# A change to a kernel

A Trainium2 kernel in Tile for eight cores. Each change is traced through the code before it is run; then its result is given, and at the end why.

## The inputs

From the reference program:

~~~python
kernel_name = 'mk_adaln_d1_jaxref_r4_9a39cb'
~~~

The reference program's inputs, by name, type and shape, before any split over the cores:

~~~text
L0_attn_x: bfloat16 [2, 1024, 1024]
L0_attn_wq: bfloat16 [1024, 1024]
L0_attn_wk: bfloat16 [1024, 1024]
L0_attn_wv: bfloat16 [1024, 1024]
L0_attn_wo: bfloat16 [1024, 1024]
L0_ffn_W_base: bfloat16 [1024, 1024]
L0_ffn_b_base: bfloat16 [1024]
L0_ffn_W_gate: bfloat16 [8, 1024]
L0_ffn_W_thr: bfloat16 [1024]
L0_ffn_b_thr: bfloat16 [1]
L0_ffn_A_w: bfloat16 [8, 16, 1024]
L0_ffn_B_w: bfloat16 [8, 1024, 16]
L0_c: bfloat16 [2, 1024]
L0_wmod: bfloat16 [1024, 6144]
~~~

## The kernel

This version passes the check below.

~~~python
import ml_dtypes
import numpy as np
import concourse.bass as bass
from concourse import mybir
from concourse.libnrt import (
    PhysicalAddress,
    get_dma_mask_from_physical,
    logical_to_physical_core_id,
)
from concourse.kernels.custom_comms.mesh import (
    tile_mesh_allgather_device,
    tile_mesh_alltoall_device,
)
F32 = mybir.dt.float32
F16 = mybir.dt.float16
BF16 = mybir.dt.bfloat16
AF = mybir.ActivationFunctionType
OP = mybir.AluOpType
AX = mybir.AxisListType
GROUPS = [list(range(8))]
P = 128
SYNC = mybir.DependencyInfo(mybir.DependencyClass.Sync, mybir.DependencyReason.DATA)
NOSYNC = mybir.DependencyInfo(mybir.DependencyClass.NoSync, mybir.DependencyReason.DATA)
NEG = -1.0e30
SCALE = 1.0 / float(np.sqrt(32.0))
def input_shard_spec():
    col4 = (None, ("core_a", "core_b"))
    return {
        "L0_attn_wq": col4,
        "L0_attn_wk": col4,
        "L0_attn_wv": col4,
        "L0_ffn_W_base": (("core_a", "core_b", "hbm"), None),
        "L0_ffn_B_w": (None, ("core_a", "core_b", "hbm"), None),
    }
def _tables():
    inv = 1.0 / 10000.0 ** (np.arange(0, 32, 2).astype(np.float32) / 32.0)
    f = np.outer(np.arange(1024), inv).astype(np.float32)
    j = np.arange(P) % 32
    cosT = np.cos(f)[:, j // 2].T
    sinT = np.sin(f)[:, j // 2].T * np.where(j % 2 == 0, -1.0, 1.0)[:, None]
    perm = np.zeros((P, P))
    perm[np.arange(P) ^ 1, np.arange(P)] = 1.0
    cs = np.concatenate([cosT, sinT], axis=1).astype(np.float16)
    ip = np.concatenate([np.eye(P), perm], axis=1).astype(np.float16)
    k = np.arange(P)
    causal = np.concatenate(
        [
            np.where(k[None, :] > k[:, None], NEG, 0.0),
            np.where(k[:, None] > k[None, :], NEG, 0.0),
        ],
        axis=1,
    ).astype(ml_dtypes.bfloat16)
    sel = np.zeros((P, 8, 3), np.float32)
    for c in range(8):
        sel[:, c, c % 2] = 1.0
        sel[:, c, 2] = c // 4
    sel = sel.reshape(P, 24)
    return cs, ip, causal, sel
def kernel(tc, ins, outs):
    nc = tc.nc
    x = ins["L0_attn_x"]
    wq, wk, wv, wo = (ins["L0_attn_" + n] for n in ("wq", "wk", "wv", "wo"))
    wmod, cin = ins["L0_wmod"], ins["L0_c"]
    W_base, b_base = ins["L0_ffn_W_base"], ins["L0_ffn_b_base"]
    W_gate, W_thr, b_thr = ins["L0_ffn_W_gate"], ins["L0_ffn_W_thr"], ins["L0_ffn_b_thr"]
    A_w, B_w = ins["L0_ffn_A_w"], ins["L0_ffn_B_w"]
    out = outs[0]
    cs_np, ip_np, causal_np, sel_np = _tables()
    cs_d = nc.inline_tensor(cs_np, name="cs_tab")
    ip_d = nc.inline_tensor(ip_np, name="ip_tab")
    causal_d = nc.inline_tensor(causal_np, name="causal_tab")
    sel_d = nc.inline_tensor(sel_np, name="sel_tab")
    pid = nc.sync.partition_id()
    with (
        tc.tile_pool(name="const", bufs=1) as cp,
        tc.tile_pool(name="work", bufs=2) as wp,
        tc.tile_pool(name="ps", bufs=1, space=bass.MemoryType.PSUM) as pp,
    ):
        nc.scalar.preload_act_table_set("natural_log_exp_and_others")
        NB = {"S": 2, "T": 3, "O": 1, "pj": 2}
        def psum(shape, dt, name, tag):
            return pp.tile(shape, dt, name=name, tag=tag, bufs=NB[tag])
        csm = cp.tile([16, P], BF16, name="csm")
        nc.sync.dma_start(out=csm[:], in_=cin[:, :].rearrange("b (k p) -> (b k) p", p=P))
        sel = cp.tile([P, 3], F32, name="sel")
        nc.scalar.dma_start(out=sel[:], in_=sel_d[:, bass.ds(nc.scalar.snap(nc.scalar.partition_id() * 3), 3)])
        ip = cp.tile([P, 256], F16, name="ip")
        nc.scalar.dma_start(out=ip[:], in_=ip_d[:, :])
        ident, perm = ip[:, 0:128], ip[:, 128:256]
        wmA = cp.tile([P, 8, 256], BF16, name="wmA")
        nc.sync.dma_start(
            out=wmA[:],
            in_=wmod[:, bass.ds(pid * 256, 256)].rearrange("(k p) n -> p k n", p=P),
        )
        xt_all = cp.tile([P, 8, 1024], BF16, name="xt_all", tag="xog")
        xt = []
        xa = x[:, :, :].flatten_outer_dims()
        arow = nc.sync.snap((pid * 1024) & 1024)
        for i in range(8):
            xt.append(xt_all[:, i, :])
        def load_x(i):
            nc.sync.dma_start(out=xt[i], in_=xa[bass.ds(arow + i * P, P), :])
        for i in range(4):
            load_x(i)
        ones1 = cp.tile([1, P], BF16, name="ones1")
        nc.vector.memset(ones1[:], 1.0)
        eps = cp.tile([P, 1], F32, name="eps")
        nc.vector.memset(eps[:], 1e-5)
        QZ = [[[cp.tile([P, 512], F16, name=f"qz{h}{e}{s}") for s in range(2)] for e in range(2)] for h in range(2)]
        KZ = [[[cp.tile([P, 512], F16, name=f"kz{h}{g}{s}") for s in range(2)] for g in range(4)] for h in range(2)]
        MROW = [32, 0, 96, 64]
        for s in range(2):
            for h in range(2):
                for g in range(4):
                    nc.vector.memset(KZ[h][g][s][:], 0.0)
        def kz_ones(s):
            for h in range(2):
                for g in range(4):
                    nc.gpsimd.memset(KZ[h][g][s][MROW[g] : MROW[g] + 1, :], 1.0)
        mx = [cp.tile([P, 4, P], F16, name=f"mx{i}") for i in range(2)]
        V = [cp.tile([P, 8, 33], F16, name=f"V{k}") for k in range(8)]
        kz_ones(0)
        c32 = cp.tile([16, P], F32, name="c32")
        nc.scalar.activation(c32[:], csm[:], AF.Exp, scale=-1.0)
        nc.scalar.activation(c32[:], c32[:], AF.Ln, bias=1.0)
        nc.scalar.activation(c32[:], c32[:], AF.Exp, scale=-1.0)
        c16s = cp.tile([16, P], F16, name="c16s")
        nc.vector.tensor_tensor(c16s[:], c32[:], csm[:], OP.mult)
        psc = psum([P, 16], F16, "psc", "pj")
        nc.tensor.transpose(psc[:], c16s[:], ident[:16, :16])
        cT = cp.tile([P, 2, 8], F16, name="cT")
        nc.vector.tensor_copy(cT[:], psc[:].rearrange("p (b k) -> p b k", b=2))
        def mod_cols(w, ps):
            for blk in range(2):
                for k in range(8):
                    nc.tensor.matmul(
                        ps[:, blk, :], lhsT=w[:, k, blk * P : (blk + 1) * P], rhs=cT[:, :, k],
                        start=blk == 0 and k == 0, stop=blk == 1 and k == 7,
                    )
        psA = psum([P, 2, 2], F32, "psA", "pj")
        mod_cols(wmA, psA)
        colA = cp.tile([P, 2, 2], F32, name="colA")
        nc.vector.tensor_scalar(colA[:], psA[:], sel[:, 2:3], None, OP.add)
        allA = cp.tile([P, 16, 2], F32, name="allA")
        tile_mesh_allgather_device(
            tc, allA[:].rearrange("p (r k) b -> p r (k b)", r=8), colA[:].rearrange("p k b -> p (k b)"),
            "R p f -> S p R f", replica_groups=GROUPS,
        )
        nc.vector.tensor_copy(xt[4][0:1, 0:1], colA[0:1, 0, 0:1])
        w3 = {}
        w3["k"] = cp.tile([P, 8, 256], BF16, name="wk", tag="wkt")
        load_x(4)
        nc.sync.dma_start(out=w3["k"][:], in_=wk[:, :].rearrange("(k p) n -> p k n", p=P))
        for i in range(5, 8):
            load_x(i)
        for n, w in (("q", wq),):
            w3[n] = cp.tile([P, 8, 256], BF16, name="w" + n, tag="w" + n + "t")
            nc.sync.dma_start(out=w3[n][:], in_=w[:, :].rearrange("(k p) n -> p k n", p=P))
        cs = cp.tile([P, 2048], F16, name="cs")
        nc.sync.dma_start(out=cs[:], in_=cs_d[:, :])
        w3["v"] = cp.tile([P, 8, 256], BF16, name="wv", tag="wvt")
        nc.sync.dma_start(out=w3["v"][:], in_=wv[:, :].rearrange("(k p) n -> p k n", p=P))
        causal = cp.tile([P, 256], BF16, name="causal")
        nc.sync.dma_start(out=causal[:], in_=causal_d[:, :])
        wbp = cp.tile([P, 1024], BF16, name="wbp")
        nc.sync.dma_start(out=wbp[:], in_=W_base[:, :])
        bwp = cp.tile([P, 8, 16], BF16, name="bwp")
        nc.sync.dma_start(out=bwp[:], in_=B_w[:, :, :].rearrange("e o r -> o e r"))
        wmB = cp.tile([P, 8, 512], BF16, name="wmB", tag="wmg")
        for c0, w_, src in ((0, 256, pid * 256 + 3072), (256, 128, pid * 128 + 2048), (384, 128, pid * 128 + 5120)):
            nc.sync.dma_start(
                out=wmB[:, :, c0 : c0 + w_],
                in_=wmod[:, bass.ds(src, w_)].rearrange("(k p) n -> p k n", p=P),
            )
        awp = cp.tile([P, 1024], BF16, name="awp")
        nc.sync.dma_start(out=awp[:], in_=A_w[:, :, :].rearrange("e r d -> (e r) d"))
        gt9 = cp.tile([9, 1024], BF16, name="gt9")
        nc.sync.dma_start(out=gt9[0:8, :], in_=W_gate[:, :])
        nc.sync.dma_start(out=gt9[8:9, :], in_=W_thr[:].unsqueeze(0))
        bthr = cp.tile([P, 1], BF16, name="bthr")
        nc.sync.dma_start(out=bthr[:], in_=b_thr[:].unsqueeze(0).broadcast_to([P, 1]))
        bb = cp.tile([1, 1024], BF16, name="bb")
        nc.sync.dma_start(out=bb[:], in_=b_base[:].unsqueeze(0))
        xres = []
        for t in range(2):
            r = cp.tile([P, 1024], BF16, name=f"xres{t}")
            for b in range(2):
                nc.sync.dma_start(
                    out=r[b * 64 : (b + 1) * 64, :],
                    in_=x[b, bass.ds(pid * 64 + t * 512, 64), :],
                )
            xres.append(r)
        identb = cp.tile([P, P], BF16, name="identb")
        nc.vector.tensor_copy(identb[:], ident)
        ident32 = cp.tile([P, P], F32, name="ident32")
        nc.gpsimd.tensor_copy(ident32[:], ident)
        def ln_stats(src, n, tag):
            mv = wp.tile([P, n, 2], F32, name="mv" + tag, tag="mv" + tag)
            for i in range(n):
                st = wp.tile([P, 2, 6], F32, name="st", tag="st", bufs=4)
                for h in range(2):
                    nc.vector.bn_stats(st[:, h, :], src[i][:, h * 512 : (h + 1) * 512])
                nc.vector.bn_aggr(mv[:, i, :], st[:].rearrange("p a b -> p (a b)"))
            rs = wp.tile([P, n], F32, name="rs" + tag, tag="rs" + tag)
            nc.scalar.activation(rs[:], mv[:, :, 1], AF.Ln, bias=eps[:])
            nc.scalar.activation(rs[:], rs[:], AF.Exp, scale=-0.5)
            return mv, rs
        xh_all = cp.tile([P, 8, 1024], F16, name="xh_all", tag="xhwo")
        hT = [[cp.tile([P, 512], F16, name=f"hT{k}_{s}") for s in range(2)] for k in range(8)]
        def ln1(half):
            mv, rs = ln_stats(xt[half * 4 : half * 4 + 4], 4, "a")
            for i in range(4):
                nc.vector.tensor_scalar(
                    xh_all[:, half * 4 + i, :], xt[half * 4 + i], mv[:, i, 0:1], rs[:, i : i + 1],
                    OP.subtract, OP.mult,
                )
        def ln1_T(half, tags):
            res = []
            for kk in range(4):
                pst = psum([P, 2, 512], F16, "pst", tags[kk])
                for j in range(2):
                    for i in range(4):
                        nc.tensor.transpose(
                            pst[:, j, i * P : (i + 1) * P],
                            xh_all[:, half * 4 + i, (kk * 2 + j) * P : (kk * 2 + j + 1) * P], ident,
                        )
                res.append(pst)
            return res
        def ln1_evac(half, ps):
            for k in range(8):
                src, dst = ps[k // 2][:, k % 2, :], hT[k][half][:]
                if (k // 2) % 2 == 0:
                    nc.scalar.activation(
                        dst, src, AF.Identity, bias=modA[:, k : k + 1], scale=modA[:, 8 + k : 9 + k]
                    )
                else:
                    last = nc.vector.tensor_scalar(
                        dst, src, modA[:, 8 + k : 9 + k], modA[:, k : k + 1], OP.mult, OP.add
                    )
            return last.ins
        kz_ones(1)
        for k in range(8):
            nc.gpsimd.memset(V[k][:, :, 32:33], 1.0)
        for i in range(2):
            nc.gpsimd.memset(mx[i][:], 0.0)
        ln1(0)
        t0 = ln1_T(0, ["S", "S", "T", "T"])
        modA = cp.tile([P, 16], F32, name="modA")
        nc.vector.tensor_scalar(modA[:], allA[:, :, 0], sel[:, 0:1], None, OP.mult)
        nc.vector.scalar_tensor_tensor(modA[:], allA[:, :, 1], sel[:, 1:2], modA[:], OP.mult, OP.add)
        evac0 = ln1_evac(0, t0)
        lastP = [None]
        def qkv_half(s, hgs, tags, do_v, parts="kq"):
            tl = slice(s * 512, (s + 1) * 512)
            tsin = slice(1024 + s * 512, 1536 + s * 512)
            nt = [0]
            def tag():
                nt[0] += 1
                return tags[nt[0] % len(tags)]
            for hg in hgs:
                r16s = {}
                for n in parts:
                    ps = psum([P, 512], F32, "psq", tag())
                    for k in range(8):
                        nc.tensor.matmul(
                            ps[:], lhsT=w3[n][:, k, hg * P : (hg + 1) * P], rhs=hT[k][s][:],
                            start=k == 0, stop=k == 7,
                        )
                        if k % 4 == 3:
                            yield
                    r16 = wp.tile([P, 512], F16, name="r16", tag="r16", bufs=3)
                    nc.scalar.copy(r16[:], ps[:])
                    r16s[n] = r16
                for n in parts:
                    r16 = r16s[n]
                    ps2 = psum([P, 512], F32, "psr", tag())
                    nc.tensor.matmul(ps2[:], lhsT=perm, rhs=r16[:], start=True, stop=True)
                    t1 = wp.tile([P, 512], F16, name="t1", tag="t1", bufs=2)
                    lastP[0] = nc.gpsimd.tensor_tensor(t1[:], r16[:], cs[:, tl], OP.mult).ins
                    t2 = wp.tile([P, 512], F16, name="t2", tag="t2", bufs=2)
                    nc.vector.tensor_tensor(t2[:], ps2[:], cs[:, tsin], OP.mult)
                    if n == "q":
                        for e in range(2):
                            nc.vector.tensor_tensor(QZ[hg][e][s][:], t1[:], t2[:], OP.add)
                        for g in range(4):
                            nc.gpsimd.memset(QZ[hg][g % 2][s][MROW[g] : MROW[g] + 1, :], 0.0)
                    else:
                        for g in range(4):
                            rs_ = slice(32 * g, 32 * g + 32)
                            nc.vector.tensor_tensor(KZ[hg][g][s][rs_, :], t1[rs_, :], t2[rs_, :], OP.add)
                    yield
            if do_v:
                for i in range(4):
                    kt = s * 4 + i
                    ps = psum([P, 256], F32, "psv", tag())
                    for k in range(8):
                        nc.tensor.matmul(
                            ps[:], lhsT=hT[k][s][:, i * P : (i + 1) * P], rhs=w3["v"][:, k, :],
                            start=k == 0, stop=k == 7,
                        )
                    nc.scalar.copy(V[kt][:, :, 0:32], ps[:].rearrange("p (h d) -> p h d", h=8))
                    yield
        lastT, chained = [None], [False]
        def link(i):
            if chained[0]:
                if lastT[0] is not None:
                    tc.add_manual_dep(i.ins, lastT[0].name, NOSYNC, reason="issue order")
                lastT[0] = i.ins
            return i
        def tmm(*a, **k):
            return link(nc.tensor.matmul(*a, **k))
        def ttr(*a, **k):
            return link(nc.tensor.transpose(*a, **k))
        lastA = [None]
        lastS = [None]
        units = [(qb, hg, e) for qb in (0, 1) for hg in range(2) for e in range(2)]
        otok = [cp.tile([P, 4, 256], F16, name=f"otok{t}") for t in range(2)]
        osend = [[cp.tile([P, 8, 64], F16, name=f"osend{t}{h}") for h in range(2)] for t in range(2)]
        def max_tiles(u):
            qb, hg, e = units[u]
            npart = qb + 1
            pm = wp.tile([P, 4, 2, 2], F32, name="pm", tag="pm", bufs=2)
            m = mx[u % 2]
            c0 = MROW[e]
            for qi in range(4):
                for part in range(npart):
                    diag = part == npart - 1
                    n = (qi + 1) * P if diag else 512
                    for i in range(2):
                        g = e + 2 * i
                        pss = psum([P, 512], F32, "pss", "S")
                        lastA[0] = lastS[0] = tmm(
                            pss[:, :n], lhsT=QZ[hg][e][qb][:, qi * P : (qi + 1) * P],
                            rhs=KZ[hg][g][part][:, :n], start=True, stop=not diag,
                        ).ins
                        if diag:
                            tmm(
                                pss[:, n - P : n], lhsT=identb[:], rhs=causal[:, 0:P], start=False, stop=True
                            )
                        nc.vector.tensor_reduce(
                            pm[:, qi, i, part : part + 1] if npart > 1 else m[:, qi, MROW[g] : MROW[g] + 1],
                            pss[:, :n], AX.X, OP.max, negate=True,
                        )
                        yield
            if npart > 1:
                nc.vector.tensor_tensor(
                    m[:, :, c0 : c0 + 65 : 64], pm[:, :, :, 0], pm[:, :, :, 1], OP.min
                )
        def max_rows(u):
            qb, hg, e = units[u]
            other = 2 - 2 * e
            psm = psum([P, 512], F16, "psm", "S")
            for qi in range(4):
                ttr(psm[:, qi * P : (qi + 1) * P], mx[u % 2][:, qi, :], ident)
            for i in range(2):
                r = MROW[e + 2 * i]
                if u == 7 and i:
                    nc.vector.tensor_copy(QZ[hg][e][qb][r : r + 1, :], psm[r : r + 1, :])
                else:
                    nc.scalar.copy(QZ[hg][e][qb][r : r + 1, :], psm[r : r + 1, :])
        def exp_tiles(u):
            qb, hg, e = units[u]
            nk = qb * 4 + 4
            psO = psum([P, 4, 2, 33], F32, "psO", "O")
            pend = []
            def av(kt, pt):
                d = max(kt - qb * 4, 0)
                for qi in range(d, 4):
                    for i in range(2):
                        tmm(
                            psO[:, qi, i, :], lhsT=pt[:, i, qi * P : (qi + 1) * P],
                            rhs=V[kt][:, hg * 4 + e + 2 * i, :],
                            start=kt == 0 and qi == 0 and i == 0,
                            stop=kt == nk - 1 and qi == 3 and i == 1,
                        )
            for kt in range(nk):
                d = kt - qb * 4
                lo = max(d, 0) * P
                pt = wp.tile([P, 2, 512], F16, name="pt", tag="pt", bufs=4)
                for i in range(2):
                    g = e + 2 * i
                    pT = psum([P, 512], F32, "pT", "T")
                    lastA[0] = tmm(
                        pT[:, lo:], lhsT=KZ[hg][g][kt // 4][:, (kt % 4) * P : (kt % 4 + 1) * P],
                        rhs=QZ[hg][e][qb][:, lo:], start=True, stop=d < 0,
                    ).ins
                    if not chained[0]:
                        tc.add_manual_dep(lastA[0], lastS[0].name, NOSYNC, reason="issue order")
                    if d >= 0:
                        tmm(
                            pT[:, lo : lo + P], lhsT=identb[:], rhs=causal[:, P : 2 * P], start=False, stop=True
                        )
                    nc.scalar.activation(pt[:, i, lo:], pT[:, lo:], AF.Exp, scale=SCALE)
                    yield
                pend.append((kt, pt))
                if len(pend) > 2:
                    av(*pend.pop(0))
            for p_ in pend:
                av(*p_)
            rec = wp.tile([P, 4, 2], F32, name="rec", tag="rec", bufs=2)
            nc.vector.reciprocal(rec[:], psO[:, :, :, 32])
            oo = otok[qb][:].rearrange("p q (h i c) -> p q h i c", h=4, i=2)[:, :, hg * 2 : hg * 2 + 2, e, :]
            nc.vector.tensor_tensor(
                oo, psO[:, :, :, 0:32], rec[:].unsqueeze(3).broadcast_to([P, 4, 2, 32]), OP.mult
            )
        def send_rows(u):
            qb, hg, _ = units[u]
            psx = psum([P, 512], F16, "psx", "T" if u == 7 else "S")
            for qi in range(4):
                tr = ttr(psx[:, qi * P : (qi + 1) * P], otok[qb][:, qi, hg * P : (hg + 1) * P], ident)
            if u == 7:
                lastA[0] = tr.ins
            nc.scalar.copy(osend[qb][hg][:], psx[:].rearrange("p (s f) -> p s f", s=8))
        wsh = cp.tile([P, 1160], BF16, name="wsh")
        AT = cp.tile([P, 8, 137], BF16, name="AT")
        wall = cp.tile([P, 8, 1160], BF16, name="wall")
        rowB = cp.tile([2, 512], F32, name="rowB")
        gB = nc.dram_tensor("gB_scratch", [2, 8, 512], F32)
        gbc = cp.tile([P, 2, 1024], F32, name="gbc", tag="wmg")
        modB = cp.tile([P, 8, 2, 2], F32, name="modB")
        def prep_share():
            for q4 in range(2):
                psw = psum([P, 512], BF16, "psw", "pj")
                for i in range(4):
                    k = q4 * 4 + i
                    ttr(psw[:, i * P : (i + 1) * P], wbp[:, k * P : (k + 1) * P], identb[:])
                nc.scalar.copy(wsh[:, q4 * 512 : (q4 + 1) * 512], psw[:])
                yield
            psw = psum([P, P], BF16, "psw2", "pj")
            ttr(psw[:], bwp[:].rearrange("p e r -> p (e r)"), identb[:])
            nc.scalar.copy(wsh[:, 1024:1152], psw[:])
            psC = psum([P, 2, 2], F32, "psC", "pj")
            mod_cols(wmB, psC)
            v32 = wp.tile([P, 4], F32, name="v32", tag="v32", bufs=1)
            nc.vector.tensor_scalar(v32[:], psC[:].rearrange("p k b -> p (k b)"), sel[:, 2:3], None, OP.add)
            nc.vector.tensor_copy(wsh[:, 1152:1156], v32[:])
            nc.vector.tensor_tensor(wsh[:, 1156:1160], v32[:], wsh[:, 1152:1156], OP.subtract)
            yield
            psB = psum([2, 256], F32, "psB", "pj")
            for k in range(8):
                tmm(psB[:], lhsT=cT[:, :, k], rhs=wmB[:, k, 256:512], start=k == 0, stop=k == 7)
            yield
            sgn = wp.tile([2, 256], F32, name="sgn", tag="sgn", bufs=1)
            absv = wp.tile([2, 256], F32, name="absv", tag="absv", bufs=1)
            nc.vector.tensor_scalar(sgn[:], psB[:], 0.0, 2.0, OP.is_ge, OP.mult)
            nc.scalar.activation(absv[:], psB[:], AF.Abs)
            nc.vector.tensor_scalar(absv[:], absv[:], 0.25, None, OP.max)
            nc.vector.scalar_tensor_tensor(rowB[:, 0:256], sgn[:], -1.0, absv[:], OP.add, OP.mult)
            nc.scalar.activation(absv[:], absv[:], AF.Ln)
            nc.scalar.activation(absv[:], absv[:], AF.Exp, scale=-1.0)
            nc.vector.scalar_tensor_tensor(rowB[:, 256:512], sgn[:], -1.0, absv[:], OP.add, OP.mult)
            tile_mesh_allgather_device(tc, gB[:, :, :], rowB[:], "R p f -> S p R f", replica_groups=GROUPS)
            tile_mesh_allgather_device(tc, wall[:], wsh[:], "R p f -> S p R f", replica_groups=GROUPS)
            yield
        def prep_local():
            for q4 in range(2):
                psw = psum([P, 512], BF16, "psw3", "pj")
                for i in range(4):
                    k = q4 * 4 + i
                    ttr(psw[:, i * P : (i + 1) * P], awp[:, k * P : (k + 1) * P], identb[:])
                nc.scalar.copy(
                    AT[:, q4 * 4 : q4 * 4 + 4, 0:128], psw[:].rearrange("p (k n) -> p k n", k=4)
                )
                yield
            psw = psum([P, 8, 10], BF16, "psw4", "pj")
            for k in range(8):
                ttr(psw[:, k, 0:9], gt9[:, k * P : (k + 1) * P], identb[:9, :9])
            nc.scalar.copy(AT[:, :, 128:137], psw[:, :, 0:9])
            yield
        bthrn = cp.tile([P, 1], F32, name="bthrn")
        hold = [None]
        sb16 = cp.tile([P, 8, 2], F16, name="sb16")
        def exchange(t, hg):
            orecv = cp.tile([P, 8, 64], F16, name=f"orecv{t}{hg}")
            tile_mesh_alltoall_device(tc, orecv[:], osend[t][hg][:], replica_groups=GROUPS)
            return orecv
        def warm(n):
            psd = psum([P, 512], F32, "psd", "T")
            for i in range(n):
                tmm(
                    psd[:], lhsT=osend[1][1][:, (i % 4) * 2 : (i % 4) * 2 + 2, :].rearrange("p s f -> p (s f)"),
                    rhs=wo_t[:, i % 8, 0:512], start=True, stop=True,
                )
        def pe(i):
            if lastA[0] is not None and not chained[0]:
                tc.add_manual_dep(i.ins, lastA[0].name, NOSYNC, reason="issue order")
            return i
        def mm(*a, **k):
            return pe(tmm(*a, **k))
        def prep_post():
            nc.gpsimd.tensor_tensor(
                modB[:].rearrange("p r k b -> p r (k b)"), wall[:, :, 1152:1156], wall[:, :, 1156:1160], OP.add
            )
            nc.gpsimd.tensor_copy(sb16[:], modB[:, 0:4].rearrange("p r k b -> p (r k) b"))
            rga = cp.tile([P, 1024], F32, name="rga", tag="wkt")
            for j, dst in enumerate((gbc[:, 0, :], gbc[:, 1, :], rga[:], rgb[:])):
                for b in range(2):
                    nc.sync.dma_start(
                        out=dst[b * 64 : (b + 1) * 64, :].rearrange("p (r f) -> p r f", r=8),
                        in_=gB[b, :, j * 128 : (j + 1) * 128].unsqueeze(0).broadcast_to([64, 8, 128]),
                    )
                yield
            nc.gpsimd.tensor_tensor(xga[:], xres[1][:], rga[:], OP.mult)
            yield
        def post(t, orecv, last):
            x1 = wp.tile([P, 1024], F32, name="x1", tag="x1", bufs=1)
            st = wp.tile([P, 2, 6], F32, name="st2", tag="st2", bufs=2)
            psy = [psum([P, 512], F32, "psy", "pj") for n in range(2)]
            if last:
                for n in range(2):
                    mm(psy[n][:], lhsT=ident32[:], rhs=xga[:, n * 512 : (n + 1) * 512], start=True, stop=False)
            for hg in range(2):
                if hg and last:
                    warm(2)
                for n in range(2):
                    for r in range(4):
                        lastmm = mm(
                            psy[n][:], lhsT=orecv[hg][:, 2 * r : 2 * r + 2, :].rearrange("p r f -> p (r f)"),
                            rhs=wo_t[:, r * 2 + hg, n * 512 : (n + 1) * 512],
                            start=not last and r == 0 and hg == 0, stop=r == 3 and hg == 1,
                        )
                    hold[0] = lastmm.ins
                    yield
            for n in range(2):
                sl = slice(n * 512, (n + 1) * 512)
                if last:
                    nc.vector.tensor_tensor(x1[:, sl], psy[n][:], gbc[:, 0, sl], OP.mult)
                else:
                    nc.scalar.copy(x1[:, sl], psy[n][:])
                    nc.gpsimd.tensor_tensor(x1[:, sl], x1[:, sl], gbc[:, 0, sl], OP.mult)
                    nc.gpsimd.tensor_tensor(x1[:, sl], x1[:, sl], xres[t][:, sl], OP.add)
                    yield
                nc.vector.bn_stats(st[:, n, :], x1[:, sl])
                yield
            mv = wp.tile([P, 3], F32, name="mv2", tag="mv2")
            nc.vector.bn_aggr(mv[:, 0:2], st[:].rearrange("p a b -> p (a b)"))
            rs = wp.tile([P, 1], F32, name="rs2", tag="rs2")
            nc.scalar.activation(rs[:], mv[:, 1:2], AF.Ln, bias=eps[:])
            nc.scalar.activation(rs[:], rs[:], AF.Exp, scale=-0.5)
            nc.vector.tensor_scalar(mv[:, 2:3], mv[:, 0:1], rs[:], -1.0, OP.mult, OP.mult)
            xh = wp.tile([P, 1024], F16, name="xh2", tag="xh2", bufs=1)
            nc.vector.tensor_scalar(xh[:, 0:512], x1[:, 0:512], mv[:, 0:1], rs[:], OP.subtract, OP.mult)
            yield
            nc.scalar.activation(xh[:, 512:], x1[:, 512:], AF.Identity, bias=mv[:, 2:3], scale=rs[:])
            yield
            psf = [None, None]
            if last:
                x1g = cp.tile([P, 1024], F32, name="x1g", tag="wkt")
                for n in range(2):
                    sl = slice(n * 512, (n + 1) * 512)
                    nc.gpsimd.tensor_tensor(x1g[:, sl], x1[:, sl], rgb[:, sl], OP.mult)
                warm(12)
            h2 = wp.tile([P, 8, P], F16, name="h2", tag="h2", bufs=1)
            sbv = modB[:, 0:4].rearrange("p r k b -> p (r k) b")
            cbv = modB[:, 4:8].rearrange("p r k b -> p (r k) b")
            for ks in (range(4), range(4, 8)):
                ps = psum([P, len(ks), P], F16, "psh", "pj")
                for k in ks:
                    tr = pe(ttr(ps[:, k - ks[0], :], xh[:, k * P : (k + 1) * P], ident))
                nv = 4 if ks[0] == 0 else 2
                hv = h2[:, ks[0] : ks[0] + nv, :].rearrange("p k (b c) -> p k b c", b=2)
                bc = [v[:, ks[0] : ks[0] + nv, :].unsqueeze(3).broadcast_to([P, nv, 2, 64]) for v in (cbv, sb16)]
                nc.vector.tensor_tensor(hv, ps[:, 0:nv, :].rearrange("p k (b c) -> p k b c", b=2), bc[0], OP.mult)
                nc.vector.tensor_tensor(hv, hv, bc[1], OP.add)
                for k in ks[nv:]:
                    for b in range(2):
                        nc.scalar.activation(
                            h2[:, k, b * 64 : b * 64 + 64], ps[:, k - ks[0], b * 64 : b * 64 + 64], AF.Identity,
                            bias=sbv[:, k, b : b + 1], scale=cbv[:, k, b : b + 1],
                        )
                yield
            psa = psum([P, 137], F32, "psa", "T" if last else "pj")
            def base(n, ks):
                sl = slice(n * 512, n * 512 + 512)
                for k in ks:
                    if k == 0:
                        psf[n] = psum([P, 4, P], F32, "psf", "S" if last else "pj")
                        mm(psf[n][:], lhsT=ones1[:], rhs=bb[:, sl], start=True, stop=False)
                        if last:
                            mm(psf[n][:], lhsT=ident32[:], rhs=x1g[:, sl], start=False, stop=False)
                    mm(
                        psf[n][:], lhsT=h2[:, k, :],
                        rhs=wall[:, n * 4 : n * 4 + 4, k * P : (k + 1) * P], start=False, stop=False,
                    )
            for k in range(8):
                mm(psa[:], lhsT=h2[:, k, :], rhs=AT[:, k, :], start=k == 0, stop=k == 7)
            if last:
                base(0, range(8))
                base(1, range(2))
            yield
            g1 = wp.tile([P, 8], F32, name="g1", tag="g1")
            m1 = wp.tile([P, 6], F32, name="m1", tag="m1")
            ez = wp.tile([P, 1], F32, name="ez", tag="ez")
            es = wp.tile([P, 1], F32, name="es", tag="es")
            nc.scalar.activation(ez[:], psa[:, 136:137], AF.Exp, bias=bthrn[:], scale=-1.0)
            nc.vector.tensor_reduce(m1[:, 0:1], psa[:, 128:136], AX.X, OP.max, negate=True)
            nc.scalar.activation(g1[:], psa[:, 128:136], AF.Exp, bias=m1[:, 0:1], accum_out=es[:])
            nc.vector.tensor_scalar(m1[:, 3:4], ez[:], 8.0, 1e30, OP.add, OP.min)
            if not last:
                yield
            nc.vector.tensor_scalar(g1[:], g1[:], m1[:, 3:4], es[:], OP.mult, OP.subtract)
            nc.vector.tensor_scalar(g1[:], g1[:], 0.0, None, OP.max, OP.add, accum_out=m1[:, 4:5])
            nc.vector.tensor_scalar(m1[:, 4:5], m1[:, 4:5], 0.5, 1e-20, OP.mult, OP.max)
            nc.vector.reciprocal(m1[:, 5:6], m1[:, 4:5])
            hw = wp.tile([P, 8, 16], F16, name="hw", tag="hw")
            nc.vector.scalar_tensor_tensor(
                hw[:], psa[:, 0:128].rearrange("p (e r) -> p e r", e=8), m1[:, 5:6],
                g1[:].unsqueeze(2).broadcast_to([P, 8, 16]), OP.mult, OP.mult,
            )
            yield
            pst = psum([P, P], F16, "psht", "T" if last else "S")
            pe(ttr(pst[:], hw[:].rearrange("p e r -> p (e r)"), ident))
            hwT = wp.tile([P, P], F16, name="hwT", tag="hwT")
            nc.scalar.copy(hwT[:], pst[:])
            yield
            if last:
                base(1, range(2, 8))
            else:
                for n in range(2):
                    for k4 in range(2):
                        base(n, range(k4 * 4, k4 * 4 + 4))
                        yield
            o16 = wp.tile([P, 1024], BF16, name="o16", tag="o16", bufs=2)
            with tc.collective(replica_groups=GROUPS, shared_outs=[ogat[:]], sems=2, alternate_barrier_sems=True) as cc:
                for n in range(2):
                    sl = slice(n * 512, (n + 1) * 512)
                    ps = psf[n]
                    mm(ps[:], lhsT=hwT[:], rhs=wall[:, n * 4 : n * 4 + 4, 1024:1152], start=False, stop=True)
                    pv = ps[:].rearrange("p a b -> p (a b)")
                    if last:
                        done = nc.vector.tensor_tensor(o16[:, sl], pv, gbc[:, 1, sl], OP.mult)
                    else:
                        fo = wp.tile([P, 512], F32, name="fo", tag="fo", bufs=1)
                        nc.vector.tensor_tensor(fo[:], pv, gbc[:, 1, sl], OP.mult)
                        nc.vector.tensor_tensor(o16[:, sl], fo[:], x1[:, sl], OP.add)
                    for arm in tc.SwitchCoreId([mybir.EngineType.Pool], n=128):
                        rank = arm.logical % 8
                        home = logical_to_physical_core_id(arm.logical - rank, arm.node_id_4)
                        to = PhysicalAddress.from_phys(home, node_id=arm.node_id_4)
                        cc.remote_dma(
                            ogat[:, rank, sl], o16[:, sl], remote_sem=cc.sems[n],
                            pid=to.pnc, routing_id=to.rid,
                            dma_engine_mask=get_dma_mask_from_physical(int(arm) % 128, home),
                        )
                        if rank == 0:
                            total = 0
                            for r in range(8):
                                src = logical_to_physical_core_id(arm.logical + r, arm.node_id_4)
                                total += bin(get_dma_mask_from_physical(src, home)).count("1")
                            cc.wait_inc(cc.sems[n], total, acquire=[ogat[:, :, sl]])
            if not last:
                yield
            for n in range(2):
                sl = slice(n * 512, (n + 1) * 512)
                for b in range(2):
                    st_ = (nc.scalar if last and b else nc.sync).dma_start(
                        out=out[b, t * 512 : (t + 1) * 512, sl].rearrange("(r p) n -> p r n", p=64),
                        in_=ogat[b * 64 : (b + 1) * 64, :, sl],
                    )
                    tc.add_manual_dep(
                        st_.ins, done.ins.name if last else hold[0].name, SYNC, reason="behind the exchange"
                    )
        def run(g):
            for _ in g:
                pass
        def merge(*lists):
            items = []
            for li, l in enumerate(lists):
                for i, f in enumerate(l):
                    items.append(((i + 0.5) / len(l), li, i, f))
            for it in sorted(items, key=lambda z: z[:3]):
                it[3]()
        def steps(g, n):
            return [lambda: next(g, None)] * n
        def nop():
            pass
        def chain(*gs):
            for g in gs:
                yield from g
        ogat = cp.tile([P, 8, 1024], BF16, name="ogat", tag="xog")
        ntile = [8 * (u[0] + 1) for u in units]
        A = [max_tiles(u) for u in range(8)]
        B = [exp_tiles(u) for u in range(8)]
        QT = ["S", "T", "T", "S", "T"]
        q0 = qkv_half(0, [0, 1], QT, True)
        for _ in range(6):
            next(q0)
        with tc.issue_after(evac0):
            ln1(1)
        for _ in range(6):
            next(q0)
        t1 = ln1_T(1, ["pj", "O", "pj", "S"])
        ln1_evac(1, t1)
        run(q0)
        wo_t = cp.tile([P, 8, 1024], BF16, name="wo_t", tag="xhwo")
        nc.sync.dma_start(out=wo_t[:], in_=wo[:, :].rearrange("(k p) n -> p k n", p=P))
        nc.vector.tensor_scalar(bthrn[:], bthr[:], -1.0, float(np.log(8.0)), OP.mult, OP.add)
        orecv = [[None, None], [None, None]]
        def rows(u):
            def f():
                run(A[u])
                max_rows(u)
            return f
        def leave(u):
            def f():
                qb, hg, _ = units[u]
                send_rows(u)
                orecv[qb][hg] = exchange(qb, hg)
            return f
        a_all = []
        for u in range(8):
            a_all += steps(A[u], ntile[u])
        SH = 3
        pos = 0
        for u in range(8):
            pos += ntile[u]
            a_all.insert(min(pos + SH, len(a_all)) if u < 7 else len(a_all), rows(u))
            pos += 1
        taken = [0]
        def take(n):
            r = a_all[taken[0] : taken[0] + n]
            taken[0] += n
            return r
        qk1 = qkv_half(1, [0, 1], ["pj"], True)
        merge(take(22), steps(qk1, 10))
        xga = rgb = p0 = None
        for u in range(8):
            a = take([9, 9, 9, 9, 16, 16, 14, 0][u])
            s = []
            if u == 0:
                s = steps(qk1, 6)
            elif u == 1:
                run(qk1)
                s = steps(prep_share(), 5)
            elif u == 2:
                chained[0] = True
                ms = nc.gpsimd.memset(ogat[:].rearrange("p r f -> p (r f)").bitcast(F32), 0.0)
                tc.add_manual_dep(ms.ins, lastP[0].name, NOSYNC, reason="issue order")
                s = steps(prep_local(), 4)
            elif u == 3:
                xga = cp.tile([P, 1024], F32, name="xga", tag="wvt")
                rgb = cp.tile([P, 1024], F32, name="rgb", tag="wqt")
                s = steps(prep_post(), 6)
            elif u == 4:
                p0 = post(0, orecv[0], False)
                s = [nop] * 8 + steps(p0, 4)
            elif u == 5:
                s = steps(p0, 6) + [nop]
            elif u == 6:
                n1 = steps(p0, 1)
                s = n1 + n1 + [nop] + n1 * 3 + [nop] * 3 + n1 * 3
                a = a + [nop] * 2
            else:
                s = steps(p0, 3) + [nop] * 4
            b = steps(B[u], ntile[u])
            if u in (2, 4, 6):
                b.insert(3, leave(u - 1))
            merge(b, a, s)
            run(B[u])
        leave(7)()
        p1 = post(1, orecv[1], True)
        for _ in range(4):
            next(p1)
        run(p0)
        run(p1)
~~~

## The check

Each version is built for the chip and then run in the instruction-level simulator with its race detector on. The run must end, and the outputs must be finite and agree with the reference within bounds. A version can fail by a data race, a semaphore race, a deadlock, NaN or inf, wrong values, a read of memory that it has not written, or a refusal by the build. The simulator fills memory that was never written with NaN and refuses most reads of bytes that still belong to an earlier tile. Tile gives a tile its slot at its first write; tiles of one tag take their slots in the order in which the code first writes them, while other ready work may be reordered; a deadlock over slots is found when the kernel is built.

## Change 1, to the kernel above

~~~diff
--- before.py
+++ after.py
@@ -77,7 +77,7 @@
         tc.tile_pool(name="ps", bufs=1, space=bass.MemoryType.PSUM) as pp,
     ):
         nc.scalar.preload_act_table_set("natural_log_exp_and_others")
-        NB = {"S": 2, "T": 3, "O": 1, "pj": 2}
+        NB = {"S": 3, "T": 3, "O": 1, "pj": 1}
         def psum(shape, dt, name, tag):
             return pp.tile(shape, dt, name=name, tag=tag, bufs=NB[tag])
         csm = cp.tile([16, P], BF16, name="csm")
@@ -475,7 +475,7 @@
             tile_mesh_alltoall_device(tc, orecv[:], osend[t][hg][:], replica_groups=GROUPS)
             return orecv
         def warm(n):
-            psd = psum([P, 512], F32, "psd", "T")
+            psd = psum([P, 512], F32, "psd", "O")
             for i in range(n):
                 tmm(
                     psd[:], lhsT=osend[1][1][:, (i % 4) * 2 : (i % 4) * 2 + 2, :].rearrange("p s f -> p (s f)"),
@@ -505,31 +505,40 @@
         def post(t, orecv, last):
             x1 = wp.tile([P, 1024], F32, name="x1", tag="x1", bufs=1)
             st = wp.tile([P, 2, 6], F32, name="st2", tag="st2", bufs=2)
-            psy = [psum([P, 512], F32, "psy", "pj") for n in range(2)]
+            def proj(n, hg):
+                for r in range(4):
+                    i = mm(
+                        psy[n][:], lhsT=orecv[hg][:, 2 * r : 2 * r + 2, :].rearrange("p r f -> p (r f)"),
+                        rhs=wo_t[:, r * 2 + hg, n * 512 : (n + 1) * 512],
+                        start=not last and r == 0 and hg == 0, stop=r == 3 and hg == 1,
+                    )
+                hold[0] = i.ins
+            psy = [None, None]
             if last:
                 for n in range(2):
+                    psy[n] = psum([P, 512], F32, "psy", "S")
                     mm(psy[n][:], lhsT=ident32[:], rhs=xga[:, n * 512 : (n + 1) * 512], start=True, stop=False)
-            for hg in range(2):
-                if hg and last:
-                    warm(2)
                 for n in range(2):
-                    for r in range(4):
-                        lastmm = mm(
-                            psy[n][:], lhsT=orecv[hg][:, 2 * r : 2 * r + 2, :].rearrange("p r f -> p (r f)"),
-                            rhs=wo_t[:, r * 2 + hg, n * 512 : (n + 1) * 512],
-                            start=not last and r == 0 and hg == 0, stop=r == 3 and hg == 1,
-                        )
-                    hold[0] = lastmm.ins
-                    yield
+                    proj(n, 0)
+                warm(3)
+                for n in range(2):
+                    proj(n, 1)
+                yield
             for n in range(2):
                 sl = slice(n * 512, (n + 1) * 512)
                 if last:
                     nc.vector.tensor_tensor(x1[:, sl], psy[n][:], gbc[:, 0, sl], OP.mult)
                 else:
+                    psy[n] = psum([P, 512], F32, "psy", "pj")
+                    for hg in range(2):
+                        proj(n, hg)
+                        yield
                     nc.scalar.copy(x1[:, sl], psy[n][:])
                     nc.gpsimd.tensor_tensor(x1[:, sl], x1[:, sl], gbc[:, 0, sl], OP.mult)
                     nc.gpsimd.tensor_tensor(x1[:, sl], x1[:, sl], xres[t][:, sl], OP.add)
                     yield
+            for n in range(2):
+                sl = slice(n * 512, (n + 1) * 512)
                 nc.vector.bn_stats(st[:, n, :], x1[:, sl])
                 yield
             mv = wp.tile([P, 3], F32, name="mv2", tag="mv2")
@@ -539,9 +548,9 @@
             nc.scalar.activation(rs[:], rs[:], AF.Exp, scale=-0.5)
             nc.vector.tensor_scalar(mv[:, 2:3], mv[:, 0:1], rs[:], -1.0, OP.mult, OP.mult)
             xh = wp.tile([P, 1024], F16, name="xh2", tag="xh2", bufs=1)
-            nc.vector.tensor_scalar(xh[:, 0:512], x1[:, 0:512], mv[:, 0:1], rs[:], OP.subtract, OP.mult)
-            yield
-            nc.scalar.activation(xh[:, 512:], x1[:, 512:], AF.Identity, bias=mv[:, 2:3], scale=rs[:])
+            nc.vector.tensor_scalar(xh[:, 0:640], x1[:, 0:640], mv[:, 0:1], rs[:], OP.subtract, OP.mult)
+            yield
+            nc.scalar.activation(xh[:, 640:], x1[:, 640:], AF.Identity, bias=mv[:, 2:3], scale=rs[:])
             yield
             psf = [None, None]
             if last:
@@ -549,12 +558,18 @@
                 for n in range(2):
                     sl = slice(n * 512, (n + 1) * 512)
                     nc.gpsimd.tensor_tensor(x1g[:, sl], x1[:, sl], rgb[:, sl], OP.mult)
-                warm(12)
+                warm(6)
+                for n in range(2):
+                    sl = slice(n * 512, (n + 1) * 512)
+                    psf[n] = psum([P, 4, P], F32, "psf", "pj" if n else "S")
+                    mm(psf[n][:], lhsT=ident32[:], rhs=x1g[:, sl], start=True, stop=False)
+                    mm(psf[n][:], lhsT=ones1[:], rhs=bb[:, sl], start=False, stop=False)
+                warm(3)
             h2 = wp.tile([P, 8, P], F16, name="h2", tag="h2", bufs=1)
             sbv = modB[:, 0:4].rearrange("p r k b -> p (r k) b")
             cbv = modB[:, 4:8].rearrange("p r k b -> p (r k) b")
             for ks in (range(4), range(4, 8)):
-                ps = psum([P, len(ks), P], F16, "psh", "pj")
+                ps = psum([P, len(ks), P], F16, "psh", "T" if last else "pj")
                 for k in ks:
                     tr = pe(ttr(ps[:, k - ks[0], :], xh[:, k * P : (k + 1) * P], ident))
                 nv = 4 if ks[0] == 0 else 2
@@ -573,11 +588,9 @@
             def base(n, ks):
                 sl = slice(n * 512, n * 512 + 512)
                 for k in ks:
-                    if k == 0:
-                        psf[n] = psum([P, 4, P], F32, "psf", "S" if last else "pj")
+                    if k == 0 and not last:
+                        psf[n] = psum([P, 4, P], F32, "psf", "pj")
                         mm(psf[n][:], lhsT=ones1[:], rhs=bb[:, sl], start=True, stop=False)
-                        if last:
-                            mm(psf[n][:], lhsT=ident32[:], rhs=x1g[:, sl], start=False, stop=False)
                     mm(
                         psf[n][:], lhsT=h2[:, k, :],
                         rhs=wall[:, n * 4 : n * 4 + 4, k * P : (k + 1) * P], start=False, stop=False,
@@ -586,7 +599,6 @@
                 mm(psa[:], lhsT=h2[:, k, :], rhs=AT[:, k, :], start=k == 0, stop=k == 7)
             if last:
                 base(0, range(8))
-                base(1, range(2))
             yield
             g1 = wp.tile([P, 8], F32, name="g1", tag="g1")
             m1 = wp.tile([P, 6], F32, name="m1", tag="m1")
@@ -613,26 +625,30 @@
             hwT = wp.tile([P, P], F16, name="hwT", tag="hwT")
             nc.scalar.copy(hwT[:], pst[:])
             yield
-            if last:
-                base(1, range(2, 8))
-            else:
-                for n in range(2):
-                    for k4 in range(2):
-                        base(n, range(k4 * 4, k4 * 4 + 4))
+            o16 = wp.tile([P, 1024], BF16, name="o16", tag="o16", bufs=2)
+            for n in range(2):
+                sl = slice(n * 512, (n + 1) * 512)
+                if last and n == 0:
+                    base(1, range(2))
+                elif last:
+                    base(1, range(2, 8))
+                else:
+                    base(n, range(4))
+                    yield
+                    base(n, range(4, 8))
+                mm(psf[n][:], lhsT=hwT[:], rhs=wall[:, n * 4 : n * 4 + 4, 1024:1152], start=False, stop=True)
+                pv = psf[n][:].rearrange("p a b -> p (a b)")
+                if last:
+                    done = nc.vector.tensor_tensor(o16[:, sl], pv, gbc[:, 1, sl], OP.mult)
+                else:
+                    fo = wp.tile([P, 512], F32, name="fo", tag="fo", bufs=1)
+                    nc.vector.tensor_tensor(fo[:], pv, gbc[:, 1, sl], OP.mult)
+                    nc.vector.tensor_tensor(o16[:, sl], fo[:], x1[:, sl], OP.add)
+                    if n == 0:
                         yield
-            o16 = wp.tile([P, 1024], BF16, name="o16", tag="o16", bufs=2)
             with tc.collective(replica_groups=GROUPS, shared_outs=[ogat[:]], sems=2, alternate_barrier_sems=True) as cc:
                 for n in range(2):
                     sl = slice(n * 512, (n + 1) * 512)
-                    ps = psf[n]
-                    mm(ps[:], lhsT=hwT[:], rhs=wall[:, n * 4 : n * 4 + 4, 1024:1152], start=False, stop=True)
-                    pv = ps[:].rearrange("p a b -> p (a b)")
-                    if last:
-                        done = nc.vector.tensor_tensor(o16[:, sl], pv, gbc[:, 1, sl], OP.mult)
-                    else:
-                        fo = wp.tile([P, 512], F32, name="fo", tag="fo", bufs=1)
-                        nc.vector.tensor_tensor(fo[:], pv, gbc[:, 1, sl], OP.mult)
-                        nc.vector.tensor_tensor(o16[:, sl], fo[:], x1[:, sl], OP.add)
                     for arm in tc.SwitchCoreId([mybir.EngineType.Pool], n=128):
                         rank = arm.logical % 8
                         home = logical_to_physical_core_id(arm.logical - rank, arm.node_id_4)
@@ -689,7 +705,7 @@
             ln1(1)
         for _ in range(6):
             next(q0)
-        t1 = ln1_T(1, ["pj", "O", "pj", "S"])
+        t1 = ln1_T(1, ["pj", "O", "S", "S"])
         ln1_evac(1, t1)
         run(q0)
         wo_t = cp.tile([P, 8, 1024], BF16, name="wo_t", tag="xhwo")
@@ -710,7 +726,7 @@
         a_all = []
         for u in range(8):
             a_all += steps(A[u], ntile[u])
-        SH = 3
+        SH = 4
         pos = 0
         for u in range(8):
             pos += ntile[u]
@@ -721,7 +737,7 @@
             r = a_all[taken[0] : taken[0] + n]
             taken[0] += n
             return r
-        qk1 = qkv_half(1, [0, 1], ["pj"], True)
+        qk1 = qkv_half(1, [0, 1], ["pj", "T", "T"], True)
         merge(take(22), steps(qk1, 10))
         xga = rgb = p0 = None
         for u in range(8):
@@ -743,23 +759,23 @@
                 s = steps(prep_post(), 6)
             elif u == 4:
                 p0 = post(0, orecv[0], False)
-                s = [nop] * 8 + steps(p0, 4)
+                s = [nop] * 6 + steps(p0, 6)
             elif u == 5:
-                s = steps(p0, 6) + [nop]
+                n1 = steps(p0, 1)
+                s = [nop] * 3 + n1 * 4 + [nop] + n1 * 2 + [nop]
             elif u == 6:
                 n1 = steps(p0, 1)
-                s = n1 + n1 + [nop] + n1 * 3 + [nop] * 3 + n1 * 3
+                s = n1 + [nop] + n1 * 2 + [nop] * 2 + n1 + [nop] + n1 * 2
                 a = a + [nop] * 2
             else:
-                s = steps(p0, 3) + [nop] * 4
+                s = steps(p0, 2) + [nop] * 4
+                p1 = post(1, orecv[1], True)
             b = steps(B[u], ntile[u])
             if u in (2, 4, 6):
-                b.insert(3, leave(u - 1))
+                b.insert(5, leave(u - 1))
             merge(b, a, s)
             run(B[u])
         leave(7)()
-        p1 = post(1, orecv[1], True)
-        for _ in range(4):
-            next(p1)
+        next(p1)
         run(p0)
         run(p1)
~~~

### Trace

1. Hunks in order.
 - `NB`: "S" goes 2 to 3, "pj" goes 2 to 1.
 - `warm`: `psd` moves from "T" to "O".
 - `post`: `proj` helper. The first half takes one "pj" `psy` at a time; the last half takes two "S" `psy`, with `warm(3)` between the hg halves. The `bn_stats` loop is split off.
 - `xh`: split at column 640.
 - Last half: `psf` is opened early on "S" and "pj", with `x1g` before the bias; `warm(6)` and `warm(3)`. `psh` moves to "T".
 - `base`: opens `psf` only when not last; `base(1, range(2))` moves later.
 - Closing matmul and `o16` move out of the collective.
 - `ln1_T(1, ...)` tags become pj, O, S, S.
 - `SH` goes 3 to 4.
 - `qk1` tags become pj, T, T.
 - Step lists for u = 4..7 change, `b.insert(5, ...)`, and `p1` is created at u = 7.

2. PSUM total: 3 + 3 + 1 + 1 = 8 tiles of at most 2 KiB. The Trainium skill's PSUM page gives 8 banks of 2 KiB per partition, so the space fits exactly.

3. Can the single "pj" slot lock up? In `post(0)` the order is psy0, psy1, psh, psh, psa, psf0, psf1. `nc.scalar.copy(x1[:, sl], psy[n][:])` precedes the write of psy1. Both psh tiles are read by the `h2` writes before the next tile opens, and psa's last reader `hw` precedes psf0. `fo` reads psf0 before `base(1, range(4))` opens psf1. In `prep_share`, each psw is copied out, psC is read into `v32`, and only then does psB open. No holder waits on a later tile of its tag.

4. `qk1` tags: `nt` is raised before indexing, so the first tiles take T, T, pj, T, then T, pj, T, T, then pj, T, T, pj for psv. Each is evacuated by `r16`, `t2` or the `V` copy, none of which needs a later pT. A half-accumulated psq holds one of three T slots, and its remaining matmuls need no further slot. No cycle appears.

5. The last half: two psy on "S", psf0 on the third "S", psf1 on "pj", which p0 has finished with. "T" carries psh, psh, psa, psht; psht takes the first psh slot after `h2` has read it. `warm` on "O" follows psO of u = 7, whose readers are `rec` and the `oo` multiply. Its operands are `osend[1][1]`, written in `leave(7)`, and `wo_t`, loaded earlier. Every operand has a writer.

6. `psf` in the last half: the first matmul is `ident32` by `x1g` with `start=True`, then the bias with `start=False`, then `base`, then the `hwT` matmul with `stop=True`. One start per bank; the early opening loses nothing, because the intervening transposes go to "T" banks.

7. Is `orecv[1]` complete when `p1` is made at u = 7? The list is passed by reference and the generator body first runs at `next(p1)`, after `leave(7)()` fills entry 1. Closed there.

8. Count of `p0` yields: 6 in the projection, 2 after bn_stats, 2 for xh, 2 for psh, 4 through hwT, 3 in the new loop, 1 after the collective: 20. Steps given: 6 + 6 + 6 + 2 = 20. So `run(p0)` only issues the output DMAs, with `hold[0]` already p1's last projection matmul. `x1` with one buffer is next written by `run(p1)`, after p0's reads. For u = 4, `leave(3)` sits at 5.5/17 = 0.32 and the first p0 step at 6.5/12 = 0.54, so `orecv[0][1]` exists.

9. `SH = 4`: do the rows still precede their readers? `ntile` is 8, 8, 8, 8, 16, 16, 16, 16. `rows(u)` lands at pos + 4:
 - u0: 8 + 4 = 12, then pos 9.
 - u1: 17 + 4 = 21.
 - u2: 26 + 4 = 30.
 - u3: 35 + 4 = 39.
 - u4: 52 + 4 = 56.
 - u5: 69 + 4 = 73.
 - u6: 86 + 4 = 90.
 - u7: the end, 103.

 The takes are 22, then 9, 9, 9, 9, 16, 16, 14, with running ends 22, 31, 40, 49, 58, 74, 90, 104. Rows 0 and 1 (12, 21) fall before 22. Rows 2 to 5 (30, 39, 56, 73) fall before 31, 40, 58, 74, each ahead of its own unit. `rows(6)` at index 90 is not in the u = 5 take, which covers 74..89. It becomes the first item of the u = 6 take. With SH 3 it stood at 89, the last item of u = 5.

10. Does `merge` still put it before `exp_tiles(6)`? At u = 6, `b` has 16 steps plus `leave(5)`, 17 items; `a` has 14 plus two `nop`, 16 items. The first b key is 0.5/17 = 0.0294; the first a key is 0.5/16 = 0.0313. The first exp step is therefore traced first. It runs up to its first yield: kt = 0, i = 0, matmul of `KZ[1][0][0]` with `QZ[1][0][1]`, then `Exp`. The second b key, 0.088, comes after `rows(6)`.

11. What does that matmul read? `max_rows(6)` writes the negated maximum to row `MROW[0]` = 32 of `QZ[1][0][1]`. Before it, the row holds zeros from `nc.gpsimd.memset(QZ[hg][g % 2][s][MROW[g] : MROW[g] + 1, :], 0.0)`. So the bytes are written and finite. Tile orders by code order: the later row write waits for this read, so there is no race, but also no correction.

12. Effect: for unit 6, i = 0, key tile 0, `pt` is exp(SCALE·s), while tiles 1..7 use exp(SCALE·(s − max)). Both enter the same psO numerator and the ones column, so `rec` does not cancel the factor: the first 128 keys are overweighted by exp(SCALE·max) for all 512 queries of the second half. That is one of eight heads on every core. An fp16 overflow in `pt` needs SCALE·s above about 11; the input scale is not printed.

13. Remaining places: `xh[:, 640:]` with bias `mv[:, 2:3]` has its writer just above. `done` is the n = 1 product, written before the collective. `b.insert(5, ...)` places the leaves within units whose needed `otok` was finished by `run(B[u])`.

14. Weighing: slots, banks, starts and operands close. The one fault is certain on every schedule, since it lies in traced order: key tile 0 of unit 6, first head, is exponentiated without its maximum. The forecast is finite wrong values in the second-half rows. The doubt is magnitude: small scores could keep the error within the bounds, and very large ones would give inf instead.

Verdict before the run: it gives wrong values (chance of passing: 24 in 100).

### Result

The version produced NaN or inf.

~~~text
concourse.bass_interp.WorkerFailure: Worker process crashed during simulation: 1 (exit code 1), 2 (exit code 1), 3 (exit code 1), 4 (exit code 1), 5 (exit code 1), 6 (exit code 1), 7 (exit code 1), 8 (exit code 1)
Worker 1 raised bass_rust.NonfiniteError: dt.float32@pT_1739_set:[[512, 128], [1, 512]]_acted has 41 nonfinite elements, 0.06256103515625%
(The other workers' errors are in this exception's `raised`, and on stderr.)
~~~

## Trying a fix

Steps 9 to 12 found it: `rows(6)` at index 90 misses unit 5's take. The 41 nonfinite elements, 0.0626 percent of the 128 by 512 `pT`, fit unit 6's first, unshifted `Exp`. Taking 17 and 13 restores the order and keeps `SH = 4`.

~~~diff
--- before.py
+++ after.py
@@ -742,5 +742,5 @@
         xga = rgb = p0 = None
         for u in range(8):
-            a = take([9, 9, 9, 9, 16, 16, 14, 0][u])
+            a = take([9, 9, 9, 9, 16, 17, 13, 0][u])
             s = []
             if u == 0:
~~~

The running ends become 22, 31, 40, 49, 58, 74, 91, 104, so index 90 closes unit 5's take and index 103, `rows(7)`, still falls in unit 6's. Every maximum row then precedes its unit. The row written belongs to no head of unit 5, and each `mx` buffer is read before its reuse. The remaining risk is a fault in the reordered last half, such as a race or values, which the early stop hid. Chance of passing: 88 in 100.

The patched version passed the check.

The pass confirms that index 90 in unit 5's take removes the nonfinite values; the patched version was not run on a chip. The order itself is cured, and `SH = 4` stays. It gives up only the old boundary of 16 and 14 items: `rows(6)` is again traced among unit 5's steps. `SH = 3` would be the other place, at the cost of that line of the change. No run tested the other hunks alone.

## Why change 1 failed

Tile keeps the traced order of two accesses to the same bytes when at least one of them is a write, so a maximum row has to be traced before the first `exp_tiles` matmul that reads it, and after the unit's `max_tiles` matmuls, which read the row as zeros. Nothing in `merge` ensures the first of these; here the slice ends do, while `run(A[u])` in `rows` gives the second. In the passing kernel `SH = 3` put the item at 89, the last of the u = 5 take.

A chip would be harmed too (not run): the unshifted tile enters `psO`, so attention is wrong whether or not the conversion gives inf.

The trace in hindsight. Steps 9 to 11 found the cause and their numbers hold. The wrong turn is the weighing in step 14, "The forecast is finite wrong values". Step 12 had noted that "An fp16 overflow in `pt` needs SCALE·s above about 11"; step 14 kept inf only as a doubt, for very large scores. The code gave reason to lean the other way: `pt` is F16, and the kernel spends `max_tiles` and `max_rows` on taking a maximum out before the `Exp` in `exp_tiles`. One nonfinite element in that tile on any core is enough, and the check stops on it on the way, before outputs are compared.

Step 13 is loosely put: the `run(B[u])` that finishes the `otok` a leave needs is the one run in the earlier trips, not in the leave's own trip. Its conclusion stands. The yield count of 20 in step 8 is right.

To carry over. When a change shifts items in a hand-sliced issue list, recompute each index against the slice ends and the merge keys. If the late item is a softmax maximum, ask first whether the unshifted exponential fits its output dtype.
